# A change to a kernel

A Trainium2 kernel in raw Bass. Each change is traced through the code before it is run; then its result is given, and at the end why.

## The inputs

From the reference program:

~~~python
kernel_name = 'mk_adj_preln_d1_adj_r2_6f2ef9'
~~~

The reference program's inputs, by name, type and shape:

~~~text
x: float32 [16, 512, 384]
adj: float32 [16, 512, 512]
L0_gnn_Wl: float32 [2, 384, 384]
L0_gnn_bl: float32 [2, 384]
L0_gnn_Ws: float32 [2, 384, 384]
L0_gnn_bs: float32 [2, 384]
L0_gnn_Wr: float32 [2, 384, 384]
L0_gnn_br: float32 [2, 384]
L0_gnn_ln_w: float32 [2, 384]
L0_gnn_ln_b: float32 [2, 384]
~~~

## The kernel

This version passes the check below. Parts that the changes do not touch are left out, as marked.

~~~python
from contextlib import ExitStack
import concourse.bass as bass
from concourse import mybir
F32 = mybir.dt.float32
F32R = mybir.dt.float32r
# ... lines 6 to 12 stand in the diff
    assert pairs > 2
    TILES = n_rows // P
    KB = dim // P
    EXT = dim + 2
    LINE = 64
    HW_ROW = -(-EXT * 4 // LINE) * (LINE // 4)
    scale = 1.0 / float(dim) ** 0.5
    STEPS = 2 * layers
    assert (TILES, layers) == (4, 2)
# ... lines 22 to 30 stand in the diff
    SCORED = [slice(0, 3), slice(1, 4), slice(2, 4), slice(0, 4, 3)]
    OFF_BLOCKS = [slice(1, 3), slice(2, 4), slice(3, 4), slice(0, 1)]
# ... lines 33 to 35 left out
    EIGHT = (8, 8, 8, 8)
    FOUR = (4, 4, 4, 4)
    THREE = (3, 3, 3, 3)
    ONE = (1, 1, 1, 1)
    N_P = (12, 12, 12, 12)
    N_E = (0, 0, 4, 4)
    N_M = (0, 0, 1, 1)
    N_Z = (4, 4, 0, 0)
    N_HT = (0, 3, 3, 0)
# ... lines 45 to 47 left out
    LEAD_T = KB
    ctx = ExitStack()
    with ctx:
        def sb(name, shape, dt=F32):
            return ctx.enter_context(nc.sbuf_tensor(name, shape, dt))
        def sem(name):
            return ctx.enter_context(nc.semaphore(name))
        w_hi = sb("w_hi", [P, layers, KB, 3 * dim], F32R)
        w_lo = sb("w_lo", [P, layers, KB, 3 * dim], F32R)
        ht_hi = sb("ht_hi", [P, 2, KB, n_rows], F32R)
        ht_lo = sb("ht_lo", [P, 2, KB, n_rows], F32R)
        et_hi = sb("et_hi", [P, TILES, n_rows], F32R)
        et_lo = sb("et_lo", [P, TILES, n_rows], F32R)
        hw_hi = sb("hw_hi", [P, TILES, 2, HW_ROW], F32R)
        hw_lo = sb("hw_lo", [P, TILES, 2, dim], F32R)
        dg = sb("dg", [P, 2, 2, 2, P], F32R)
        e_sb = sb("e_sb", [P, TILES, n_rows])
        adj_sb = [sb(f"adj_{g}", [P, TILES, n_rows]) for g in "ab"]
        x_sb = [sb(f"x_{g}", [P, TILES, dim]) for g in "ab"]
        x_norm = sb("x_norm", [P, TILES, dim])
# ... lines 68 to 74 stand in the diff
        ident = sb("ident", [P, P])
        tri = sb("tri", [P, 2, P])
        diag_junk = sb("diag_junk", [P, TILES, P])
        hs = sb("hs", [P, TILES, EXT])
        minus_half = sb("minus_half", [P, TILES])
# ... lines 80 to 87 left out
        mv = sb("mv", [P, TILES, 2])
        var_eps = sb("var_eps", [P, TILES])
# ... lines 90 to 103 stand in the diff
        max_done = sem("max_done")
        exp_done = sem("exp_done")
# ... lines 106 to 111 left out
        p_freed = sem("p_freed")
# ... lines 113 to 116 left out
        t_ready = sem("t_ready")
# ... lines 118 to 120 left out
        hw_lo_done = sem("hw_lo_done")
        ht_f32_done = sem("ht_f32_done")
        ht_hi_done = sem("ht_hi_done")
        ht_lo_done = sem("ht_lo_done")
        x_stats_done = sem("x_stats_done")
        x_rstd_done = sem("x_rstd_done")
        x_shift_done = sem("x_shift_done")
        x_norm_act_done = sem("x_norm_act_done")
# ... lines 129 to 137 left out
        z_done = sem("z_done")
        centred = sem("centred")
        affine_done = sem("affine_done")
# ... lines 141 to 146 stand in the diff
        vec_loaded = sem("vec_loaded")
        col_loaded = sem("col_loaded")
# ... lines 149 to 151 left out
        w_lo1_done = sem("w_lo1_done")
# ... lines 153 to 155 left out
        XS = 2 * TILES + 1
        X_ACT = 2
        def at(it, s, count, per):
            return it * sum(per) + (sum(per[:s]) + count)
        def place(it, s, unit):
            return it * len(ALL_UNITS) + sum(len(ORDERS[r]) for r in range(s)) + ORDERS[s].index(unit)
        def bank(it, s, *unit):
            return rot_ps[place(it, s, unit) % ROT]
# ... lines 164 to 167 left out
                body(it, it == 0, it == pairs - 1)
        def blocks(columns, which):
# ... lines 170 to 180 stand in the diff
            def load_w(c):
                layer, kb = chunks[c]
                sp.dma_start(w_stages[c], w_t[layer, kb * P:(kb + 1) * P, :]).then_inc(w_loaded[c], 16)
            def load_bias(layer):
# ... lines 185 to 190 stand in the diff
                load_w(c)
# ... lines 192 to 223 stand in the diff
                    if not last:
                        sp.dma_start(x_sb[g][:, :, :], rows(x, it * 2 + (2 + g))).then_inc(x_loaded[g], 16)
            all_pairs(pair)
            sp.wait_ge(out_stored, 16 * (n_graphs * TILES + 1))
        @block.tensor
        def _(pe):
            def products(dst, pairs_of_operands, first=True, last=True):
                n = len(pairs_of_operands)
                for m, (a_hi, a_lo, b_hi, b_lo) in enumerate(pairs_of_operands):
                    pe.matmul(dst, a_hi, b_hi, start=first and m == 0, stop=False)
                    pe.matmul(dst[:, 0:b_lo.shape[1]], a_hi, b_lo, start=False, stop=False)
                    done = pe.matmul(dst, a_lo, b_hi, start=False, stop=last and m == n - 1)
                return done
            pe.wait_ge(zeros_done, 1)
            for _ in range(5):
                pe.matmul(rot_ps[0][:, :], diag_junk[:, 0, :], flat(diag_junk, 0, n_rows), start=True, stop=True)
            pe.wait_ge(consts, 8)
            pe.wait_ge(x_norm_dve_done, TILES - X_ACT)
            pe.wait_ge(x_norm_act_done, X_ACT)
            for db in range(KB):
                for t in range(TILES):
                    done = pe.transpose(rot_ps[(db - KB) % ROT][:, t * P:(t + 1) * P],
                                        x_norm[:, t, db * P:(db + 1) * P], ident[:, :])
                done.then_inc(t_ready, 1)
            def step(it, s, first, last):
                final = last and s == STEPS - 1
                cur, layer = s % 2, s // 2
                a_t = [ht_hi[:, cur], ht_lo[:, cur]]
                def wait_bank(*unit):
# ... lines 253 to 256 left out
                    if before[0] == "P":
                        pe.wait_ge(p_freed, at(turn, r, p_count(*before[1:]), N_P))
                    elif before[0] == "T":
                        pe.wait_ge(ht_lo_done, LEAD_T + at(turn, r, before[1] + 1, THREE))
                    else:
                        pe.wait_ge(m_copied, at(turn, r, 1, N_M))
                def scores(t):
                    pe.wait_ge(c_freed, at(it, s, t + 1, FOUR) - TILES)
                    lo, hi = t * P, (t + 1) * P
                    which = SCORED[t]
                    products(blocks(u_ps[t][:, :], which),
                             [(a_t[0][:, kb, lo:hi], a_t[1][:, kb, lo:hi],
                               blocks(a_t[0][:, kb, :], which), blocks(a_t[1][:, kb, :], which))
                              for kb in range(KB)]).then_inc(u_raw, 1)
                def project(t, n):
                    wait_bank("P", t, n)
                    lo, hi = t * P, (t + 1) * P
                    cols = slice(n * dim, (n + 1) * dim)
                    products(bank(it, s, "P", t, n)[:, 0:dim],
                             [(a_t[0][:, kb, lo:hi], a_t[1][:, kb, lo:hi],
                               w_hi[:, layer, kb, cols], w_lo[:, layer, kb, cols])
                              for kb in range(KB)]).then_inc(p_ready, 1)
                def mirror(t):
                    pe.wait_ge(off_copied, at(it, s, (4, 2, 3, 4)[t], N_OFF))
                    for column, source in MIRRORED[t]:
                        done = pe.transpose(u_ps[t][:, column * P:(column + 1) * P],
# ... lines 283 to 293 stand in the diff
                    wait_bank("M")
                    for t in range(TILES):
                        done = pe.transpose(bank(it, s, "M")[:, t * P:(t + 1) * P],
                                            neg_max[:, t:t + 1].to_broadcast([P, P]), ident[:, :])
                    done.then_inc(m_ready, 1)
                def attend(i):
                    dst = u_ps[i][:, 0:EXT]
                    lo, hi = i * P, (i + 1) * P
                    for m, j in enumerate(j for j in range(TILES) if j != i):
                        if i == 0:
                            pe.wait_ge(et_lo_done, at(it, s, j + 1, FOUR))
                            pe.wait_ge(hw_lo_done, at(it, s, 2 * j + 2, EIGHT))
                        n = int(j < i)
                        products(dst, [(et_hi[:, j, lo:hi], et_lo[:, j, lo:hi],
                                        hw_hi[:, j, n, 0:EXT], hw_lo[:, j, n, :])], first=m == 0, last=False)
                    pe.wait_ge(dg_done, at(it, s, 2 * (i + 1), N_DG))
                    products(dst, [(dg[:, i % 2, 0, n, :], dg[:, i % 2, 1, n, :],
                                    hw_hi[:, i, n, 0:EXT], hw_lo[:, i, n, :])
                                   for n in range(2)], first=False).then_inc(c_ready, 1)
                def first_scores():
                    for kb in range(KB):
                        pe.wait_ge(ht_lo_done, kb + 1)
                        for t in range(TILES):
                            lo, hi, which = t * P, (t + 1) * P, SCORED[t]
                            done = products(blocks(u_ps[t][:, :], which),
                                            [(a_t[0][:, kb, lo:hi], a_t[1][:, kb, lo:hi],
                                              blocks(a_t[0][:, kb, :], which), blocks(a_t[1][:, kb, :], which))],
                                            first=kb == 0, last=kb == KB - 1)
                            if kb == KB - 1:
                                done.then_inc(u_raw, 1)
                if first and s == 0:
                    first_scores()
                else:
                    pe.wait_ge(ht_lo_done, LEAD_T + at(it, s, 0, THREE))
                    for t in range(TILES):
                        scores(t)
                if first and s == 0:
                    pe.wait_ge(w_lo0_done, KB)
                if first and s == 2:
                    pe.wait_ge(w_lo1_done, KB)
# ... lines 334 to 337 left out
                for what in ORDERS[s][2:]:
                    if what[0] == "P":
# ... lines 340 to 370 stand in the diff
                act.activation(ht_hi[:, 0, db, :], rot_ps[(db - KB) % ROT][:, :], ACT.Relu).then_inc(ht_hi_done, 1)
            for c in range(1, KB):
                round_w(c)
            def step(it, s, first, last):
                final = last and s == STEPS - 1
                layer = s // 2
                def copy_off(t):
# ... lines 378 to 380 left out
                    act.activation(u_off[:, OFF_AT[t] * P:OFF_AT[t] * P + width],
                                   u_ps[t][:, first_block * P:first_block * P + width],
                                   ACT.Copy).then_inc(off_copied, 1)
                def exp(t):
                    if layer == 0:
                        act.wait_ge(u_full, at(it, s, MIRROR_ORDER.index(t) + 1, FOUR))
                        act.activation(u_ps[t][:, :], u_ps[t][:, :], ACT.Exp, scale=scale,
# ... lines 388 to 391 left out
                def row_sum(t):
                    act.wait_ge(max_done, at(it, s, t + 1, N_E))
                    act.activation(e_sb[:, t, :], u_ps[t][:, :], ACT.Exp, bias=neg_max[:, t:t + 1],
                                   scale=scale, accum_out=z_sum[:, s % 2, t:t + 1]).then_inc(row_sum_done, 1)
                def copy_max():
                    act.wait_ge(m_ready, at(it, s, 1, N_M))
                    act.activation(m_rows, bank(it, s, "M")[:, :], ACT.Copy).then_inc(m_copied, 1)
                def round_proj(t):
                    for n in range(2):
                        act.wait_ge(p_freed, at(it, s, p_count(t, n), N_P))
                        act.activation(hw_hi[:, t, n, 0:dim], proj[:, t % 2, n, :], ACT.Copy).then_inc(hw_hi_done, 1)
                def round_e(i):
                    act.wait_ge(masked, at(it, s, i + 1, FOUR))
                    act.activation(et_hi[:, i, :], e_sb[:, i, :], ACT.Copy).then_inc(et_hi_done, 1)
                def normalise(before):
                    act.wait_ge(shift_done, at(it, before, 1, N_SHIFT))
                    if before == 0:
                        act.wait_ge(out_stored, it * 128 + 16)
# ... lines 410 to 421 stand in the diff
                                   scale=gamma_t[:, db:db + 1]).then_inc(ht_f32_done, 1)
                    act.wait_ge(ht_f32_done, at(it, s, db + 1, N_HT))
                    act.activation(ht_hi[:, parity, db, :], ht_f32[:, db, :], ACT.Copy).then_inc(ht_hi_done, 1)
# ... lines 425 to 428 left out
                if layer == 0:
# ... lines 430 to 434 left out
                    round_e(0)
                    round_e(1)
# ... lines 437 to 444 stand in the diff
                    round_proj(0)
                    copy_max()
                    exp(0)
                    exp(1)
                    round_proj(1)
                    exp(2)
# ... lines 451 to 474 stand in the diff
                    round_w(KB + 2)
            all_pairs(lambda it, first, last: [step(it, s, first, last) for s in range(STEPS)])
        @block.vector
# ... lines 478 to 505 stand in the diff
                                         in1=ht_hi[:, 0, db, :].bitcast(F32), op0=ALU.max,
                                         op1=ALU.subtract).then_inc(ht_lo_done, 1)
            for c in range(1, KB):
                dve.wait_ge(w_hi_done, c + 1)
                dve.tensor_tensor(w_lo[:, 0, c, :], w_stages[c], w_hi[:, 0, c, :].bitcast(F32),
                                  ALU.subtract).then_inc(w_lo0_done, 1)
            dve.wait_ge(w_lo0_done, KB)
            dve.wait_ge(zeros_done, 1)
            dve.wait_ge(consts, 6)
# ... lines 515 to 522 stand in the diff
                                      accum_out=neg_max[:, t:t + 1]).then_inc(max_done, 1)
                def mask(t):
# ... lines 525 to 527 left out
                    dve.tensor_tensor(e_sb[:, t, :], u_ps[t][:, :], adj_sb[g][:, t, :],
                                      ALU.mult).then_inc(masked, 1)
                def e_low(i):
                    dve.wait_ge(et_hi_done, at(it, s, i + 1, FOUR))
                    dve.tensor_tensor(et_lo[:, i, :], e_sb[:, i, :], et_hi[:, i, :].bitcast(F32),
                                      ALU.subtract).then_inc(et_lo_done, 1)
                def shift_scores(t):
# ... lines 535 to 537 left out
                    dve.scalar_tensor_tensor(out=u_ps[t][:, :], in0=u_ps[t][:, :], scalar=scale, in1=m_rows,
                                             op0=ALU.mult, op1=ALU.add).then_inc(shifted, 1)
                def diagonal(t):
                    dve.wait_ge(masked, at(it, s, t + 1, FOUR))
                    dve.scalar_tensor_tensor(out=diag_junk[:, t, :], in0=e_sb[:, t, t * P:(t + 1) * P],
                                             scalar=1.0, in1=ident[:, :], op0=ALU.mult, op1=ALU.mult,
                                             accum_out=e_diag[:, t:t + 1]).then_inc(diag_done, 1)
                def evacuate(t, n):
                    if first and s in (0, 2) and (t, n) == (0, 0):
                        dve.wait_ge(bias_loaded[layer], 48)
                    dve.wait_ge(p_ready, at(it, s, p_count(t, n), N_P))
                    if n == 2:
                        if t == 0 and s in (1, 2):
                            dve.wait_ge(z_done, at(it, s, 0, N_Z))
                        dst = hs[:, t, 0:dim]
                    else:
                        if t >= 2:
                            dve.wait_ge(hw_lo_done, at(it, s, 2 * t + (n - 3), EIGHT))
                        dst = proj[:, t % 2, n, :]
                    dve.tensor_tensor(dst, bank(it, s, "P", t, n)[:, 0:dim], bias[:, layer, n, :],
                                      ALU.add).then_inc(p_freed, 1)
                def h_low(db):
# ... lines 560 to 571 stand in the diff
                    dve.wait_ge(den_done, at(it, s, nth, ONE))
                    dve.scalar_tensor_tensor(out=den_eps[:, cols], in0=den[:, cols], scalar=1e-12,
                                             in1=den[:, cols], op0=ALU.mult, op1=ALU.mult).then_inc(den_eps_done, 1)
                def variance(cols, nth, aggregated):
                    dve.wait_ge(den_eps_done, at(it, s, nth, ONE))
                    dve.wait_ge(aggr_done, at(it, s, aggregated, FOUR))
                    dve.tensor_tensor(var_eps[:, cols], mv[:, cols, 1], den_eps[:, cols], ALU.add).then_inc(var_done, 1)
                def centre(i):
                    if i == 0 and s == 3:
                        dve.wait_ge(out_stored, it * 128 + 16 * (1 + TILES))
                    if i == 0 and first and s == 2:
                        dve.wait_ge(vec_loaded, 32)
                    dve.scalar_tensor_tensor(out=z[:, i, :], in0=hs[:, i, 0:dim], scalar=mv[:, i, 0:1],
                                             in1=gamma[:, :], op0=ALU.subtract,
                                             op1=ALU.mult).then_inc(centred, 1)
                def affine(t):
                    dve.wait_ge(centred, at(it, s, t + 1, N_E))
                    dve.scalar_tensor_tensor(out=z[:, t, :], in0=z[:, t, :], scalar=rstd[:, t:t + 1],
                                             in1=beta[:, :], op0=ALU.mult,
                                             op1=ALU.add).then_inc(affine_done, 1)
                def add_x(t):
                    if t == 0:
                        dve.wait_ge(x_loaded[g], it * 16 + 16)
                    dve.wait_ge(affine_done, at(it, s, t + 1, N_E))
                    dve.scalar_tensor_tensor(out=z[:, t, :], in0=z[:, t, :], scalar=0.0,
                                             in1=x_sb[g][:, t, :], op0=ALU.max,
                                             op1=ALU.add).then_inc(final_done, 1)
# ... lines 599 to 604 stand in the diff
                    dve.wait_ge(c_ready, at(it, s, i + 1, FOUR))
                    dve.scalar_tensor_tensor(out=hs[:, i, 0:dim + 1], in0=hs[:, i, 0:dim + 1],
                                             scalar=e_diag[:, i:i + 1], in1=u_ps[i][:, 0:dim + 1], op0=ALU.mult,
                                             op1=ALU.add).then_inc(c_freed, 1)
                    if i > 0 and not final:
                        aggregate(i - 1)
                    dve.wait_ge(c_freed, at(it, s, i + 1, FOUR))
# ... lines 612 to 617 stand in the diff
                    evacuate(0, 1)
                    mask(1)
                    mask(2)
                    evacuate(1, 0)
# ... lines 622 to 641 stand in the diff
                        row_max(t)
                    evacuate(0, 1)
                    evacuate(1, 0)
                    evacuate(1, 1)
                    shift_scores(0)
                    shift_scores(1)
                    evacuate(2, 0)
                    shift_scores(2)
                    shift_scores(3)
                    mask(0)
# ... lines 652 to 671 stand in the diff
                    evacuate(1, 2)
                    evacuate(2, 2)
                    e_low(3)
# ... lines 675 to 686 stand in the diff
                        dve.wait_ge(stats_done, at(it, s, i + 1, FOUR))
                        aggregate(i)
# ... lines 689 to 698 left out
                for i in range(TILES):
                    finish(i)
# ... lines 701 to 718 stand in the diff
                                             op0=ALU.mult, op1=ALU.mult).then_inc(shift_done, 1)
                    return
# ... lines 721 to 723 left out
                for t in range(TILES):
                    affine(t)
# ... lines 726 to 733 stand in the diff
            pool.memset(ident[:, :], 0.0).then_inc(consts, 1)
            pool.memset(tri[:, :, :], 1.0).then_inc(consts, 1)
            pool.memset(minus_half[:, :], -0.5).then_inc(consts, 1)
            pool.wait_ge(consts, 3)
            pool.affine_select(out=ident[:, :], in_=ident[:, :], compare_op=ALU.not_equal, fill=1.0,
                               base=0, pattern=[[-1, P]], channel_multiplier=1).then_inc(consts, 1)
            pool.affine_select(out=tri[:, 0, :], in_=tri[:, 0, :], compare_op=ALU.is_gt, fill=0.0,
                               base=0, pattern=[[-1, P]], channel_multiplier=1).then_inc(consts, 1)
# ... lines 742 to 753 stand in the diff
            def split_w(c):
                pool.wait_ge(w_hi_done, c + 1)
                pool.tensor_tensor(w_lo[:, 1, c - KB, :], w_stages[c], w_hi[:, 1, c - KB, :].bitcast(F32),
                                   ALU.subtract).then_inc(w_lo1_done, 1)
            def step(it, s, first, last):
                final = last and s == STEPS - 1
                def set_ones():
                    pool.memset(hs[:, :, dim:EXT], 1.0).then_inc(ones_done, 1)
                def proj_low(t):
                    for n in range(2):
                        pool.wait_ge(hw_hi_done, at(it, s, 2 * t + (n + 1), EIGHT))
                        pool.tensor_tensor(hw_lo[:, t, n, :], proj[:, t % 2, n, :],
                                           hw_hi[:, t, n, 0:dim].bitcast(F32), ALU.subtract).then_inc(hw_lo_done, 1)
                def triangles(i):
                    if i >= 2:
                        pool.wait_ge(c_ready, at(it, s, i - 1, FOUR))
                    for part, src in enumerate((et_hi, et_lo)):
# ... lines 771 to 774 left out
                        block_t = src[:, i, i * P:(i + 1) * P].bitcast(F32)
                        pool.tensor_tensor(dg[:, i % 2, part, :, :], block_t.unsqueeze(1).to_broadcast([P, 2, P]),
                                           tri[:, :, :], ALU.mult).then_inc(dg_done, 1)
                def rstd_of(cols, nth):
                    pool.wait_ge(var_done, at(it, s, nth, ONE))
                    pool.tensor_tensor(rstd[:, cols], var_eps[:, cols], minus_half[:, cols],
# ... lines 781 to 795 stand in the diff
                    proj_low(3)
                    triangles(0)
                    triangles(1)
                if first and s == 1:
                    split_w(KB + 1)
                def close_tile(i):
                    cols = slice(i, i + 1)
                    pool.wait_ge(c_freed, at(it, s, i + 1, FOUR))
                    pool.tensor_scalar(den[:, cols], z_sum[:, s % 2, cols], 1e-10, hs[:, i, dim:dim + 1],
                                       ALU.mult, ALU.add).then_inc(den_done, 1)
                    pool.wait_ge(den_done, at(it, s, i + 1, ONE))
                    pool.tensor_scalar(den_eps[:, cols], den[:, cols], 1e-12, den[:, cols],
                                       ALU.mult, ALU.mult).then_inc(den_eps_done, 1)
                    pool.wait_ge(den_eps_done, at(it, s, i + 1, ONE))
                    pool.wait_ge(aggr_done, at(it, s, i + 1, FOUR))
                    pool.tensor_tensor(var_eps[:, cols], mv[:, cols, 1], den_eps[:, cols], ALU.add).then_inc(var_done, 1)
                    rstd_of(cols, i + 1)
                if final:
# ... lines 814 to 821 left out
                if first and s == 0:
                    split_w(KB)
# ... lines 824 to 831 stand in the diff
    import concourse.bacc as bacc
# ... lines 833 to 839 stand in the diff
        "ln_w0_t": np.transpose(np.reshape(L0_gnn_ln_w[0], (-1, P))),
        "ln_b0_t": np.transpose(np.reshape(L0_gnn_ln_b[0], (-1, P))),
    }
    arrays, args = {}, {}
    for name, value in data.items():
        a = np.ascontiguousarray(value)
        arrays[f"{name}_dram"] = a
        args[name] = nc.dram_tensor(f"{name}_dram", a.shape, mybir.dt.from_np(a.dtype), kind="ExternalInput").ap()
    args["out"] = nc.dram_tensor("out_dram", x.shape, F32, kind="ExternalOutput").ap()
    build_digcn(nc, **args)
    result = run_bass_kernel_spmd(nc, [arrays], core_ids=[0])
    return result.results[0]["out_dram"]
~~~

## The check

Each version is built for the chip and then run in the instruction-level simulator with its race detector on. The run must end, and the outputs must be finite and agree with the reference within bounds. A version can fail by a data race, a semaphore race, a deadlock, NaN or inf, wrong values, a read of memory that it has not written, or a refusal by the build. The simulator fills memory that was never written with NaN and refuses most reads of bytes that still belong to an earlier tile.

## Change 1, to the kernel above

~~~diff
--- before.py
+++ after.py
@@ -6,7 +6,7 @@
 ALU = mybir.AluOpType
 ACT = mybir.ActivationFunctionType
 P = 128
-def build_digcn(nc, x, adj_t, w_t, bl, bs, br, ln_w, ln_b, ln_w0_t, ln_b0_t, out):
+def build_digcn(nc, x, x_t, adj_t, w_t, bl, bs, br, ln_w, ln_b, ln_w0_t, ln_b0_t, out):
     n_graphs, n_rows, dim = x.shape
     layers = w_t.shape[0]
     pairs = n_graphs // 2
@@ -22,9 +22,9 @@
     PROJ = [(t, n) for t in range(TILES) for n in range(2)]
     SELF = [(t, 2) for t in range(TILES)]
     TURN = [("T", db) for db in range(KB)]
-    UNITS_0 = [("P", *p) for p in PROJ + SELF] + TURN
-    UNITS_1 = [("P", *p) for p in PROJ[:4]] + [("M",)] + [("P", *p) for p in PROJ[4:] + SELF] + TURN
-    ORDERS = [UNITS_0, UNITS_0, UNITS_1, UNITS_1]
+    UNITS_0 = [("P", *p) for p in PROJ + SELF]
+    UNITS_1 = [("P", *p) for p in PROJ[:4]] + [("M",)] + [("P", *p) for p in PROJ[4:] + SELF]
+    ORDERS = [UNITS_0, UNITS_0 + TURN, UNITS_1 + TURN, UNITS_1]
     P_ORDER = PROJ + SELF
     ROT = 4
     ALL_UNITS = [(s, u) for s in range(STEPS) for u in ORDERS[s]]
@@ -68,7 +68,7 @@
         z = sb("z", [P, TILES, dim])
         proj = sb("proj", [P, 2, 2, dim])
         u_off = sb("u_off", [P, 6 * P])
-        w_stage = sb("w_stage", [P, 3 * dim])
+        xt_sb = sb("xt_sb", [P, KB, n_rows])
         bias = sb("bias", [P, layers, 3, dim])
         gamma = sb("gamma", [P, dim])
         beta = sb("beta", [P, dim])
@@ -90,14 +90,16 @@
         rstd = sb("rstd", [P, TILES])
         shift = sb("shift", [P, TILES])
         x_stats = sb("x_stats", [P, TILES, 6])
-        x_mv = sb("x_mv", [P, TILES, 2])
+        x_mv = sb("x_mv", [P, 2, 2, TILES])
         x_var_eps = sb("x_var_eps", [P, TILES])
-        x_rstd = sb("x_rstd", [P, TILES])
         x_shift = sb("x_shift", [P, TILES])
         u_ps = [ctx.enter_context(nc.psum_tensor(f"u_ps{t}", [P, n_rows], F32)) for t in range(TILES)]
         rot_ps = [ctx.enter_context(nc.psum_tensor(f"rot_ps{t}", [P, n_rows], F32)) for t in range(ROT)]
+        rows_dram = nc.dram_tensor("rows_dram", [2, 2 * n_rows], F32, kind="Internal").ap()
+        mean_b = x_norm[:, :, :].rearrange("p t n -> p (t n)")[:, 0:n_rows]
+        rstd_b = x_norm[:, :, :].rearrange("p t n -> p (t n)")[:, n_rows:2 * n_rows]
         m_rows = u_off[:, 0:n_rows]
-        ht_f32 = x_norm[:, :, :].rearrange("p t n -> p (t n)").rearrange("p (k n) -> p k n", n=n_rows)
+        ht_f32 = proj[:, :, :, :].rearrange("p a b d -> p (a b d)").rearrange("p (k n) -> p k n", n=n_rows)
         u_raw = sem("u_raw")
         u_full = sem("u_full")
         off_copied = sem("off_copied")
@@ -141,6 +143,11 @@
         final_done = sem("final_done")
         x_first = [sem(f"x_first_{t}") for t in range(TILES)]
         x_norm_loaded = sem("x_norm_loaded")
+        x_rows_stored = sem("x_rows_stored")
+        x_rows_spread = sem("x_rows_spread")
+        xt_loaded = sem("xt_loaded")
+        xt_centred = sem("xt_centred")
+        xt_scaled = sem("xt_scaled")
         x_loaded = [sem(f"x_loaded_{g}") for g in "ab"]
         adj_loaded = [sem(f"adj_loaded_{g}") for g in "ab"]
         bias_loaded = [sem(f"bias_loaded_{layer}") for layer in range(layers)]
@@ -170,11 +177,12 @@
             return columns.rearrange("p (b c) -> p b c", c=P)[:, which, :]
         def rows(dram, graph):
             return dram[graph].rearrange("(t p) n -> p t n", p=P)
+        def stat_rows(dram, graph):
+            return dram[graph].rearrange("(p t) n -> p t n", t=TILES)
         def flat(tile, lo, hi):
             return tile[:, :, :].rearrange("p t n -> p (t n)")[:, lo:hi]
         chunks = [(layer, kb) for layer in range(layers) for kb in range(KB)]
-        w_stages = [flat(e_sb, 0, 3 * dim), flat(z, 0, 3 * dim), w_stage[:, :]]
-        w_stages += [w_stage[:, :]] * KB
+        w_stages = [flat(e_sb, 0, 3 * dim), flat(z, 0, 3 * dim)] + [flat(x_sb[1], 0, 3 * dim)] * (1 + KB)
         block = ctx.enter_context(nc.Block())
         @block.sync
         def _(sp):
@@ -185,6 +193,18 @@
                 for n, vec in enumerate((bl, br, bs)):
                     sp.dma_start(bias[:, layer, n, :],
                                  vec[layer:layer + 1, :].to_broadcast([P, dim])).then_inc(bias_loaded[layer], 16)
+            def load_stat_rows(graph):
+                sp.dma_start(x_norm[:, :, :], stat_rows(x, graph)).then_inc(x_norm_loaded, 16)
+            def load_xt(graph):
+                sp.dma_start(xt_sb[:, :, :], x_t[graph].rearrange("(k p) n -> p k n", p=P)).then_inc(xt_loaded, 16)
+            def store_x_rows(graph):
+                sp.wait_ge(x_rstd_done, graph + 1)
+                sp.dma_start(rows_dram[graph % 2].rearrange("(q p t) -> p q t", q=2, t=TILES),
+                             x_mv[:, graph % 2, :, :]).then_inc(x_rows_stored, 16)
+            def spread_x_rows(graph):
+                sp.wait_ge(x_rows_stored, 16 * graph)
+                sp.dma_start(flat(x_norm, 0, 2 * n_rows),
+                             rows_dram[graph % 2:graph % 2 + 1, :].to_broadcast([P, 2 * n_rows])).then_inc(x_rows_spread, 16)
             for t in range(0, TILES, 2):
                 sp.dma_start(x_norm[:, t, :], rows(x, 0)[:, t, :]).then_inc(x_first[t], 16)
             for c in range(KB):
@@ -192,32 +212,51 @@
             load_bias(0)
             sp.dma_start(adj_sb[0][:, :, :], rows(adj_t, 0)).then_inc(adj_loaded[0], 16)
             sp.wait_ge(t_ready, KB)
-            sp.dma_start(x_norm[:, :, :], rows(x, 1)).then_inc(x_norm_loaded, 16)
+            load_stat_rows(1)
+            load_xt(1)
             sp.dma_start(gamma_t[:, :], ln_w0_t[:, :]).then_inc(col_loaded, 16)
             sp.dma_start(beta_t[:, :], ln_b0_t[:, :]).then_inc(col_loaded, 16)
             sp.dma_start(adj_sb[1][:, :, :], rows(adj_t, 1)).then_inc(adj_loaded[1], 16)
             load_bias(1)
             sp.dma_start(gamma[:, :], ln_w[1:2, :].to_broadcast([P, dim])).then_inc(vec_loaded, 16)
             sp.dma_start(beta[:, :], ln_b[1:2, :].to_broadcast([P, dim])).then_inc(vec_loaded, 16)
-            for g in range(2):
-                sp.dma_start(x_sb[g][:, :, :], rows(x, g)).then_inc(x_loaded[g], 16)
+            sp.dma_start(x_sb[0][:, :, :], rows(x, 0)).then_inc(x_loaded[0], 16)
             sp.wait_ge(w_lo0_done, KB)
             load_w(KB)
+            store_x_rows(1)
+            spread_x_rows(1)
             def pair(it, first, last):
+                next_a, next_b = it * 2 + 2, it * 2 + 3
+                if not last:
+                    sp.wait_ge(xt_scaled, KB * (next_a - 1))
+                    load_stat_rows(next_a)
+                    sp.wait_ge(ht_lo_done, LEAD_T + at(it, 0, KB, THREE))
+                    load_xt(next_a)
                 if first:
-                    for c in range(1, KB):
-                        sp.wait_ge(w_lo1_done, c)
-                        load_w(KB + c)
+                    sp.wait_ge(w_lo1_done, 1)
+                    load_w(KB + 1)
+                if not last:
+                    sp.wait_ge(x_stats_done, next_a * XS + TILES)
+                    load_stat_rows(next_b)
+                    store_x_rows(next_a)
+                    store_x_rows(next_b)
+                    spread_x_rows(next_a)
+                if first:
+                    sp.wait_ge(w_lo1_done, 2)
+                    load_w(KB + 2)
+                    sp.wait_ge(w_lo1_done, KB)
+                    sp.dma_start(x_sb[1][:, :, :], rows(x, 1)).then_inc(x_loaded[1], 16)
                 for g in range(2):
                     s = 2 + g
                     if not last:
                         sp.wait_ge(masked, at(it, s, TILES, FOUR))
                         sp.dma_start(adj_sb[g][:, :, :], rows(adj_t, it * 2 + (2 + g))).then_inc(adj_loaded[g], 16)
                         if g == 0:
+                            sp.wait_ge(xt_scaled, KB * next_a)
+                            spread_x_rows(next_b)
+                        else:
                             sp.wait_ge(ht_lo_done, LEAD_T + at(it, s, KB, THREE))
-                        else:
-                            sp.wait_ge(t_ready, LEAD_T + at(it, s, KB, THREE))
-                        sp.dma_start(x_norm[:, :, :], rows(x, it * 2 + (2 + g))).then_inc(x_norm_loaded, 16)
+                            load_xt(next_b)
                     for t in range(TILES):
                         sp.wait_ge(final_done, it * (2 * TILES) + (TILES * g + t + 1))
                         sp.dma_start(rows(out, it * 2 + g)[:, t, :], z[:, t, :]).then_inc(out_stored, 16)
@@ -283,11 +322,10 @@
                                             u_off[:, source * P:(source + 1) * P], ident[:, :])
                     done.then_inc(u_full, 1)
                 def turn_h(db):
-                    src = z if s in (1, 2) else x_norm
                     wait_bank("T", db)
                     for t in range(TILES):
                         done = pe.transpose(bank(it, s, "T", db)[:, t * P:(t + 1) * P],
-                                            src[:, t, db * P:(db + 1) * P], ident[:, :])
+                                            z[:, t, db * P:(db + 1) * P], ident[:, :])
                     done.then_inc(t_ready, 1)
                 def spread_max():
                     pe.wait_ge(max_done, at(it, s, TILES, N_E))
@@ -340,31 +378,27 @@
                         project(*what[1:])
                     elif what[0] == "M":
                         spread_max()
-                    elif not final:
+                    else:
                         if what[1] == 0:
-                            if s in (1, 2):
-                                pe.wait_ge(z_done, at(it, s, 0, N_Z))
-                            else:
-                                nth = it * 2 + (2 if s == 0 else 3)
-                                pe.wait_ge(x_norm_act_done, X_ACT + TILES * (nth - 1))
+                            pe.wait_ge(z_done, at(it, s, 0, N_Z))
                         turn_h(what[1])
                 for i in range(TILES):
                     attend(i)
             all_pairs(lambda it, first, last: [step(it, s, first, last) for s in range(STEPS)])
         @block.scalar
         def _(act):
-            def x_normalise(count, tiles):
-                act.wait_ge(x_shift_done, count)
-                for t in tiles:
+            def x_normalise_first():
+                act.wait_ge(x_shift_done, 1)
+                for t in range(X_ACT):
                     act.activation(x_norm[:, t, :], x_norm[:, t, :], ACT.Identity, bias=x_shift[:, t:t + 1],
-                                   scale=x_rstd[:, t:t + 1]).then_inc(x_norm_act_done, 1)
+                                   scale=x_mv[:, 0, 1, t:t + 1]).then_inc(x_norm_act_done, 1)
             def round_w(c):
                 layer, kb = chunks[c]
                 act.wait_ge(w_loaded[c], 16)
                 act.activation(w_hi[:, layer, kb, :], w_stages[c], ACT.Copy).then_inc(w_hi_done, 1)
             for t in range(1, TILES, 2):
                 act.dma_start(x_norm[:, t, :], rows(x, 0)[:, t, :]).then_inc(x_first[t], 16)
-            x_normalise(1, range(X_ACT))
+            x_normalise_first()
             round_w(0)
             for db in range(KB):
                 act.wait_ge(t_ready, db + 1)
@@ -410,12 +444,15 @@
                     for t in range(TILES):
                         act.activation(z[:, t, :], hs[:, t, 0:dim], ACT.Identity, bias=shift[:, t:t + 1],
                                        scale=rstd[:, t:t + 1]).then_inc(z_done, 1)
+                def round_x(db):
+                    graph = it * 2 + (1 if s == 0 else 2)
+                    act.wait_ge(xt_scaled, KB * (graph - 1) + (db + 1))
+                    act.activation(ht_hi[:, 1 - s % 2, db, :], xt_sb[:, db, :], ACT.Copy).then_inc(ht_hi_done, 1)
                 def round_h(db):
-                    act.wait_ge(t_ready, LEAD_T + at(it, s, db + 1, THREE))
+                    act.wait_ge(t_ready, LEAD_T + at(it, s, db + 1, N_HT))
                     src, parity = bank(it, s, "T", db)[:, :], 1 - s % 2
-                    if s in (0, 3):
-                        act.activation(ht_hi[:, parity, db, :], src, ACT.Relu).then_inc(ht_hi_done, 1)
-                        return
+                    if db == 0:
+                        act.wait_ge(hw_lo_done, at(it, s, 2 * TILES, EIGHT))
                     if first and s == 1 and db == 0:
                         act.wait_ge(col_loaded, 32)
                     act.activation(ht_f32[:, db, :], src, ACT.Relu, bias=beta_t[:, db:db + 1],
@@ -437,8 +474,6 @@
                     round_proj(1)
                     round_e(2)
                     round_e(3)
-                    if s == 0 and not first:
-                        x_normalise(it * 2 + 2, range(0, 2))
                 else:
                     for t in range(TILES):
                         row_sum(t)
@@ -451,24 +486,16 @@
                     round_e(0)
                     exp(3)
                     round_e(1)
-                    if s == STEPS - 1 and not last:
-                        x_normalise(it * 2 + 3, range(0, 2))
                 if first and s == 1:
                     round_w(KB + 1)
                 round_proj(2)
                 if layer == 1:
                     round_e(2)
                     round_e(3)
-                if s == 0 and not first:
-                    x_normalise(it * 2 + 2, range(2, TILES))
-                elif s == STEPS - 1 and not last:
-                    x_normalise(it * 2 + 3, range(2, TILES))
                 round_proj(3)
-                if first and s == 0:
-                    x_normalise(2, range(TILES))
                 if not final:
                     for db in range(KB):
-                        round_h(db)
+                        round_h(db) if s in (1, 2) else round_x(db)
                 if first and s == 0:
                     round_w(KB)
                 if first and s == 1:
@@ -478,28 +505,29 @@
         def _(dve):
             def x_statistics(t):
                 dve.bn_stats(x_stats[:, t, :], x_norm[:, t, :]).then_inc(x_stats_done, 1)
-            def x_variance(count):
+            def x_variance(graph):
+                dve.wait_ge(x_stats_done, graph * XS + TILES)
                 for t in range(TILES):
-                    dve.bn_aggr(x_mv[:, t, :], x_stats[:, t, :]).then_inc(x_stats_done, 1)
-                dve.wait_ge(x_stats_done, (count - 1) * XS + 2 * TILES)
-                dve.tensor_scalar(x_var_eps[:, :], x_mv[:, :, 1], 1e-5, None, ALU.add).then_inc(x_stats_done, 1)
-            def x_shift_of(count):
-                dve.wait_ge(x_rstd_done, count)
-                dve.scalar_tensor_tensor(out=x_shift[:, :], in0=x_mv[:, :, 0], scalar=-1.0, in1=x_rstd[:, :],
+                    dve.bn_aggr(x_mv[:, graph % 2, :, t], x_stats[:, t, :]).then_inc(x_stats_done, 1)
+                dve.wait_ge(x_stats_done, graph * XS + 2 * TILES)
+                if graph > 0:
+                    dve.wait_ge(x_rstd_done, graph)
+                dve.tensor_scalar(x_var_eps[:, :], x_mv[:, graph % 2, 1, :], 1e-5, None,
+                                  ALU.add).then_inc(x_stats_done, 1)
+            def x_normalise_first():
+                dve.wait_ge(x_rstd_done, 1)
+                dve.scalar_tensor_tensor(out=x_shift[:, :], in0=x_mv[:, 0, 0, :], scalar=-1.0, in1=x_mv[:, 0, 1, :],
                                          op0=ALU.mult, op1=ALU.mult).then_inc(x_shift_done, 1)
-            def x_normalise_rest():
+                dve.wait_ge(x_shift_done, 1)
                 for t in range(X_ACT, TILES):
-                    dve.tensor_scalar(x_norm[:, t, :], x_norm[:, t, :], x_rstd[:, t:t + 1], x_shift[:, t:t + 1],
+                    dve.tensor_scalar(x_norm[:, t, :], x_norm[:, t, :], x_mv[:, 0, 1, t:t + 1], x_shift[:, t:t + 1],
                                       ALU.mult, ALU.add).then_inc(x_norm_dve_done, 1)
             dve.memset(diag_junk[:, :, :], 0.0).then_inc(zeros_done, 1)
             for t in range(TILES):
                 dve.wait_ge(x_first[t], 16)
                 x_statistics(t)
-            dve.wait_ge(x_stats_done, TILES)
-            x_variance(1)
-            x_shift_of(1)
-            dve.wait_ge(x_shift_done, 1)
-            x_normalise_rest()
+            x_variance(0)
+            x_normalise_first()
             for db in range(KB):
                 dve.wait_ge(ht_hi_done, db + 1)
                 dve.scalar_tensor_tensor(out=ht_lo[:, 0, db, :], in0=rot_ps[(db - KB) % ROT][:, :], scalar=0.0,
@@ -515,8 +543,16 @@
             def step(it, s, first, last):
                 final = last and s == STEPS - 1
                 g, layer = s % 2, s // 2
-                early = first and s == 0
-                ahead = None if last else {2: it * 2 + 3, 3: it * 2 + 4}.get(s)
+                next_a, next_b = it * 2 + 2, it * 2 + 3
+                def x_stats_of(graph, tiles):
+                    if tiles[0] == 0:
+                        dve.wait_ge(x_norm_loaded, 16 * graph)
+                    for t in tiles:
+                        x_statistics(t)
+                def x_scale(graph, db):
+                    dve.wait_ge(xt_centred, KB * (graph - 1) + (db + 1))
+                    dve.scalar_tensor_tensor(out=xt_sb[:, db, :], in0=xt_sb[:, db, :], scalar=0.0, in1=rstd_b,
+                                             op0=ALU.max, op1=ALU.mult).then_inc(xt_scaled, 1)
                 def row_max(t):
                     dve.wait_ge(u_full, at(it, s, MIRROR_ORDER.index(t) + 1, FOUR))
                     dve.tensor_scalar(e_sb[:, t, :], u_ps[t][:, :], -scale, None, ALU.mult, ALU.min,
@@ -560,12 +596,9 @@
                     dve.wait_ge(ht_hi_done, LEAD_T + at(it, s, db + 1, THREE))
                     parity = 1 - s % 2
                     hi = ht_hi[:, parity, db, :].bitcast(F32)
-                    if s in (0, 3):
-                        dve.scalar_tensor_tensor(out=ht_lo[:, parity, db, :], in0=bank(it, s, "T", db)[:, :], scalar=0.0,
-                                                 in1=hi, op0=ALU.max, op1=ALU.subtract).then_inc(ht_lo_done, 1)
-                    else:
-                        dve.tensor_tensor(ht_lo[:, parity, db, :], ht_f32[:, db, :], hi,
-                                          ALU.subtract).then_inc(ht_lo_done, 1)
+                    src = ht_f32 if s in (1, 2) else xt_sb
+                    dve.tensor_tensor(ht_lo[:, parity, db, :], src[:, db, :], hi,
+                                      ALU.subtract).then_inc(ht_lo_done, 1)
                 def denominator(cols, nth):
                     dve.scalar_tensor_tensor(out=den[:, cols], in0=z_sum[:, s % 2, cols], scalar=1e-10,
                                              in1=hs[:, cols, dim], op0=ALU.mult, op1=ALU.add).then_inc(den_done, 1)
@@ -599,6 +632,7 @@
                 def finish(i):
                     if i == 0:
                         dve.wait_ge(diag_done, at(it, s, TILES, FOUR))
+                        dve.wait_ge(p_freed, at(it, s, 3 * TILES, N_P))
                         dve.wait_ge(ones_done, at(it, s, 1, ONE))
                     else:
                         dve.wait_ge(stats_done, at(it, s, i, FOUR))
@@ -612,6 +646,12 @@
                     dve.bn_stats(stats[:, i, :], hs[:, i, 0:dim]).then_inc(stats_done, 1)
                 def aggregate(i):
                     dve.bn_aggr(mv[:, i, :], stats[:, i, :]).then_inc(aggr_done, 1)
+                if first and s == 0:
+                    x_stats_of(1, range(TILES))
+                    x_variance(1)
+                if s == 1 and not last:
+                    x_stats_of(next_a, range(TILES))
+                    x_variance(next_a)
                 if layer == 0:
                     evacuate(0, 0)
                     mask(0)
@@ -622,20 +662,25 @@
                     mask(3)
                     e_low(0)
                     evacuate(1, 1)
+                    if s == 1 and not last:
+                        x_stats_of(next_b, range(0, 2))
                     e_low(1)
                     e_low(2)
                     evacuate(2, 0)
-                    if early:
-                        dve.wait_ge(x_norm_loaded, 16)
-                        x_statistics(0)
+                    if s == 1 and not last:
+                        x_stats_of(next_b, range(2, TILES))
                     e_low(3)
+                    if s == 1 and not last:
+                        x_variance(next_b)
                     diagonal(0)
                     evacuate(2, 1)
-                    if early:
-                        x_statistics(1)
                     diagonal(1)
                     diagonal(2)
                     diagonal(3)
+                    evacuate(3, 0)
+                    evacuate(3, 1)
+                    for t in range(TILES):
+                        evacuate(t, 2)
                 else:
                     evacuate(0, 0)
                     for t in range(TILES):
@@ -652,20 +697,10 @@
                     evacuate(2, 1)
                     mask(1)
                     mask(2)
-                if early:
-                    x_statistics(2)
-                    x_statistics(3)
-                    dve.wait_ge(x_stats_done, XS + TILES)
-                evacuate(3, 0)
-                if early:
-                    x_variance(2)
-                if layer == 1:
+                    evacuate(3, 0)
                     mask(3)
                     e_low(0)
-                evacuate(3, 1)
-                if early:
-                    x_shift_of(2)
-                if layer == 1:
+                    evacuate(3, 1)
                     e_low(1)
                     evacuate(0, 2)
                     e_low(2)
@@ -675,12 +710,12 @@
                     evacuate(3, 2)
                     for t in range(TILES):
                         diagonal(t)
-                else:
-                    for t in range(TILES):
-                        evacuate(t, 2)
-                if not final:
+                if s in (1, 2):
                     for db in range(KB):
                         h_low(db)
+                if s == 0:
+                    for db in range(KB):
+                        x_scale(next_a - 1, db)
                 if final:
                     for i in range(TILES):
                         finish(i)
@@ -701,18 +736,16 @@
                     if layer == 1 and 0 < i < TILES - 1:
                         dve.wait_ge(aggr_done, at(it, s, i, FOUR))
                         centre(i - 1)
-                    if ahead is not None and i in (1, 2):
-                        if i == 1:
-                            dve.wait_ge(x_norm_loaded, (ahead - 1) * 16)
-                        x_statistics(2 * i - 2)
-                        x_statistics(2 * i - 1)
+                    if s in (0, 3) and i < 2:
+                        for db in ((0,), (1, 2))[i]:
+                            h_low(db)
+                    if s == 2 and not last and i in (1, 2):
+                        for db in ((0, 1), (2,))[i - 1]:
+                            x_scale(next_a, db)
                 dve.wait_ge(stats_done, at(it, s, TILES, FOUR))
                 denominator(slice(0, TILES), 1)
                 aggregate(TILES - 1)
                 variance(slice(0, TILES), 1, TILES)
-                if ahead is not None:
-                    dve.wait_ge(x_stats_done, (ahead - 1) * XS + TILES)
-                    x_variance(ahead)
                 if layer == 0:
                     dve.wait_ge(rstd_done, at(it, s, 1, ONE))
                     dve.scalar_tensor_tensor(out=shift[:, :], in0=mv[:, :, 0], scalar=-1.0, in1=rstd[:, :],
@@ -726,8 +759,6 @@
                     if t > 0:
                         add_x(t - 1)
                 add_x(TILES - 1)
-                if ahead is not None:
-                    x_shift_of(ahead)
             all_pairs(lambda it, first, last: [step(it, s, first, last) for s in range(STEPS)])
         @block.gpsimd
         def _(pool):
@@ -742,12 +773,18 @@
             pool.affine_select(out=tri[:, 1, :], in_=tri[:, 1, :], compare_op=ALU.is_gt, fill=0.0,
                                base=0, pattern=[[1, P]], channel_multiplier=-1).then_inc(consts, 1)
             pool.memset(rstd[:, :], 0.0).then_inc(out_stored, 16)
-            def x_rstd_of(count):
-                pool.wait_ge(x_stats_done, count * XS)
-                pool.tensor_tensor(x_rstd[:, :], x_var_eps[:, :], minus_half[:, :], ALU.pow).then_inc(x_rstd_done, 1)
+            def x_rstd_of(graph):
+                pool.wait_ge(x_stats_done, (graph + 1) * XS)
+                pool.tensor_tensor(x_mv[:, graph % 2, 1, :], x_var_eps[:, :], minus_half[:, :],
+                                   ALU.pow).then_inc(x_rstd_done, 1)
+            def x_centre(graph):
+                pool.wait_ge(xt_loaded, 16 * graph)
+                pool.wait_ge(x_rows_spread, 16 * graph)
+                for db in range(KB):
+                    pool.tensor_tensor(xt_sb[:, db, :], xt_sb[:, db, :], mean_b, ALU.subtract).then_inc(xt_centred, 1)
             pool.memset(hw_hi[:, :, :, dim:dim + 1].bitcast(F32), 1.0).then_inc(consts, 1)
             pool.memset(hw_hi[:, :, :, dim + 1:EXT].bitcast(F32), 0.0).then_inc(consts, 1)
-            x_rstd_of(1)
+            x_rstd_of(0)
             pool.wait_ge(w_hi_done, 1)
             pool.tensor_tensor(w_lo[:, 0, 0, :], w_stages[0], w_hi[:, 0, 0, :].bitcast(F32),
                                ALU.subtract).then_inc(w_lo0_done, 1)
@@ -781,15 +818,23 @@
                                        ALU.pow).then_inc(rstd_done, 1)
                 if not (first and s == 0):
                     pool.wait_ge(den_done, at(it, s, 0, ONE))
+                if first and s == 0:
+                    x_rstd_of(1)
+                if s == 1 and not last:
+                    x_rstd_of(it * 2 + 2)
                 proj_low(0)
                 set_ones()
                 proj_low(1)
+                if s == 0:
+                    x_centre(it * 2 + 1)
+                if s == 2 and not last:
+                    x_centre(it * 2 + 2)
                 if s < 2:
                     triangles(0)
                     proj_low(2)
-                    if first and s == 0:
-                        x_rstd_of(2)
                     triangles(1)
+                    if s == 1 and not last:
+                        x_rstd_of(it * 2 + 3)
                     proj_low(3)
                 else:
                     proj_low(2)
@@ -824,8 +869,6 @@
                 if first and s == 1:
                     split_w(KB + 2)
                 rstd_of(slice(0, TILES), 1)
-                if s >= 2 and not last:
-                    x_rstd_of(it * 2 + (s + 1))
             all_pairs(lambda it, first, last: [step(it, s, first, last) for s in range(STEPS)])
 def kernel(x, adj, L0_gnn_Wl, L0_gnn_bl, L0_gnn_Ws, L0_gnn_bs, L0_gnn_Wr, L0_gnn_br, L0_gnn_ln_w, L0_gnn_ln_b):
     import numpy as np
@@ -833,7 +876,7 @@
     from concourse.bass_utils import run_bass_kernel_spmd
     nc = bacc.Bacc("TRN2", target_bir_lowering=False, num_devices=1)
     data = {
-        "x": x, "adj_t": np.transpose(adj, (0, 2, 1)),
+        "x": x, "x_t": np.transpose(x, (0, 2, 1)), "adj_t": np.transpose(adj, (0, 2, 1)),
         "w_t": np.transpose(np.concatenate((L0_gnn_Wl, L0_gnn_Wr, L0_gnn_Ws), axis=1), (0, 2, 1)),
         "bl": L0_gnn_bl, "bs": L0_gnn_bs, "br": L0_gnn_br,
         "ln_w": L0_gnn_ln_w, "ln_b": L0_gnn_ln_b,
~~~

### Trace

1. Hunks in order.
 - Signature: `x_t` is added.
 - Orders: `TURN` stays only in steps 1 and 2. Bank rotation changes.
 - Buffers: `w_stage` is dropped, `xt_sb` is new; `x_mv` becomes [P,2,2,TILES]; `x_rstd` is dropped; `rows_dram`, `mean_b` and `rstd_b` are new; `ht_f32` moves from `x_norm` to `proj`.
 - Semaphores: `x_rows_stored`, `x_rows_spread`, `xt_loaded`, `xt_centred`, `xt_scaled`.
 - Weight stages: chunks 2 to 5 go to `x_sb[1]`.
 - SP: four helpers, a new prelude, a new `pair`.
 - PE: `turn_h` reads only `z`; the step 0 and 3 waits are gone.
 - ACT: `round_x`, a `hw_lo_done` wait in `round_h`, fewer `x_normalise` calls.
 - DVE: statistics by graph, `x_scale`, moved `h_low`, `evacuate` regrouped.
 - Pool: `x_rstd_of`, `x_centre`.
 - Host: `x_t` is passed.

2. Rotation. Take KB=3, dim=384, n_rows=512. The orders have 12, 15, 16 and 13 units, in all 56, a multiple of 4, so banks repeat per pair. The lead transposes use banks 1, 2, 3. `first_scores` waits `ht_lo_done` up to 3 before any project on them. The T wait keeps `THREE` because `h_low` still increments three times in every nonfinal step; `t_ready` now uses `N_HT` = (0,3,3,0), matching the remaining turns. These counts agree. Lines 253 to 256 are left out.

3. Layout. `stat_rows` uses "(p t) n", so partition p, slot t is row 4p+t. `store_x_rows` writes "(q p t) -> p q t" from `x_mv[:, graph % 2, :, :]`, so row n's mean lands at n and its rstd at 512+n. The spread puts them in `x_norm` [0:512] and [512:1024], the `mean_b` and `rstd_b` views. `xt_sb` columns are row n. `x_scale` gives max(x-mean,0)*rstd, equal to the old relu of the normalised value since rstd is positive. Values are right.

4. Space. Large buffers: w 55296, ht 24576, et 16384, hw 12800+12288, dg 4096, e_sb 8192, adj 16384, x_sb 12288, x_norm, z, proj and xt_sb 6144 each, u_off 3072, bias 9216, gamma and beta 3072, ident 512, tri 1024, diag_junk 2048, hs 6176. The sum is 212000 bytes against about 208 KiB. The visible small tensors are 16 to 96 bytes each; with lines 80 to 87 left out they plausibly come to 500 to 800 bytes. It is tight, but no overflow is shown.

5. Does `ht_f32` over `proj` collide? 2*2*384 = 3*512 = 1536 elements. ACT writes it after `act.wait_ge(hw_lo_done, at(it, s, 2 * TILES, EIGHT))`, so Pool's last read of `proj` is over. The next `evacuate` write waits `p_ready`, behind PE's wait on the full `ht_lo_done`, hence after `h_low` has read it. Closed both ways.

6. Does the first pair hang? DVE starts step 0 with `x_stats_of(1)`, `x_variance(1)` (needs `x_rstd_done` 1, from the Pool prelude). Pool does `x_rstd_of(1)` at 18. SP, after `w_lo0_done` 3, loads chunk 3, stores rows 1 at `x_rstd_done` 2, and spreads. Pool's `x_centre(1)` follows `proj_low(1)`; DVE has evacuated what that needs before `x_scale`. ACT `round_x` follows; DVE `h_low(0)` comes after `finish(0)`, which needs no new ht. Step 0 ends.

7. Step 1, it=0. SP: `xt_scaled` 3, load rows of graph 2; `ht_lo_done` 6, `load_xt(2)`; `w_lo1_done` 1 (Pool, step 0), chunk 4; `x_stats_done` 22, load rows of graph 3. DVE `x_variance(2)` needs `x_rstd_done` 2, then `x_variance(3)` needs 3, given by Pool's `x_rstd_of(2)` at the step head. Pool's `x_rstd_of(3)` waits 36, reached when `x_variance(3)` ends, before `proj_low(3)`. No cycle. Chunk 5 then waits `w_lo1_done` 2 from `split_w(KB + 1)`, reachable.

8. Are `x_norm` overwrites guarded? Load 2 comes after `xt_scaled` 3 (which implies centring). Load 3 comes after all four `bn_stats` of graph 2. Spread 2 comes after `x_rstd_done` 4, so graph 3's statistics are finished. Spread 3 comes after `xt_scaled` 6. Closed.

9. Is each wait on a shared DMA semaphore unambiguous? `xt_loaded`, `x_norm_loaded` and `x_rows_spread` have one DMA in flight at a time: each next issue waits for a consumer of the previous one. `x_rows_stored` differs. SP issues `store_x_rows(next_a)`, `store_x_rows(next_b)`, `spread_x_rows(next_a)` consecutively.

10. Values for it=0. Store 1 completed earlier, because spread 1 waited 16, so the count is 16. Store 2 issues at `x_rstd_done` 3, store 3 at `x_rstd_done` 4. The wait between them concerns Pool's rstd; nothing waits for store 2. Both add 16 to `x_rows_stored`, total 48. Then spread 2 runs `sp.wait_ge(x_rows_stored, 16 * graph)` with graph=2, that is 32. Store 3's 16 increments alone bring 16 to 32, as does a mixture such as 8 and 8.

11. Does the shared SP queue order the two stores? The Trainium skill's DMA page says completion is not FIFO per issuing engine, and that two DMAs in flight on one semaphore let an earlier wait pass on the later one's increments; it asks for one semaphore per in-flight slot. So the wait of 32 can be met by different increments, and spread 2 may read `rows_dram[0]` before store 2 has landed. The time gap between the two issues makes this unlikely in practice but orders nothing.

12. Does any other wait cover it? Spread 3 waits 48, the total, but comes later. Before spread 2, SP's remaining waits (`x_rstd_done`, `x_stats_done`) come from Pool and DVE and do not depend on store 2. The surrounding code avoids this shape: `x_first` has one semaphore per tile, `w_loaded[c]` one per chunk, `bias_loaded` and `col_loaded` are waited at their totals, and `out_stored` is waited with all issued stores counted. The pattern repeats at it=1, with 64 waited while 80 is possible.

13. Remaining places. The `x_mv` slot 1 rewrite for graph 3 comes after store 1 was observed through the spread, centre and scale chain. Chunk 3 reuses `x_sb[1]` after `w_lo0_done` 3; chunks 4 and 5 after `w_lo1_done` 1 and 2; x graph 1 loads after 3. `round_x` in step 0 writes ht parity 1, last read by PE in the previous step 3, before the `u_full` that ACT consumed. These close.

14. Weighing. Arithmetic, layout, slot reuse and progress hold. The one open fault is `x_rows_stored`: two outstanding stores with a wait below their total, in every pair but the last. The same fault underlies a possible data race on `rows_dram`, but the ambiguous wait is met first. The forecast is a semaphore race; the doubt is whether the detector treats DMAs of one queue as ordered.

Verdict before the run: it fails with a semaphore race (chance of passing: 17 in 100).

### Result

The version failed with a semaphore race.

~~~text
SemaphoreRace: SP (I-92) waits for semaphore $146 x_rows_stored >= 32, which can be met by SP (I-88) (incremented it to 32) and also by SP (I-90) (incremented it to 48): on hardware the wait may pass after either.
~~~

## Trying a fix

Steps 9 to 12 found this: I-88 and I-90 are the stores of graphs 2 and 3, raising `x_rows_stored` to 32 and 48, and I-92 is the wait of spread 2. A repair can count only the row's own store. One semaphore per `graph % 2` does so; moving spread 2 ahead would lose its cover by `x_rstd_done` 4.

~~~diff
--- before.py
+++ after.py
@@ -144,5 +144,5 @@
         x_first = [sem(f"x_first_{t}") for t in range(TILES)]
         x_norm_loaded = sem("x_norm_loaded")
-        x_rows_stored = sem("x_rows_stored")
+        x_rows_stored = [sem(f"x_rows_stored_{g}") for g in "ab"]
         x_rows_spread = sem("x_rows_spread")
         xt_loaded = sem("xt_loaded")
@@ -201,7 +201,7 @@
                 sp.wait_ge(x_rstd_done, graph + 1)
                 sp.dma_start(rows_dram[graph % 2].rearrange("(q p t) -> p q t", q=2, t=TILES),
-                             x_mv[:, graph % 2, :, :]).then_inc(x_rows_stored, 16)
+                             x_mv[:, graph % 2, :, :]).then_inc(x_rows_stored[graph % 2], 16)
             def spread_x_rows(graph):
-                sp.wait_ge(x_rows_stored, 16 * graph)
+                sp.wait_ge(x_rows_stored[graph % 2], 16 * ((graph + 1) // 2))
                 sp.dma_start(flat(x_norm, 0, 2 * n_rows),
                              rows_dram[graph % 2:graph % 2 + 1, :].to_broadcast([P, 2 * n_rows])).then_inc(x_rows_spread, 16)
~~~

Graphs 1, 3, 5 count on one semaphore and 2, 4 on the other, so `(graph + 1) // 2` gives 1, 1, 2, 2, 3, the exact total on each. A store reuses its semaphore only after the spread of its predecessor has waited. The additions are one semaphore and no SBUF bytes. The doubt is a second fault that the early stop hid, in the reused `x_norm`, `xt_sb` or `proj`, or in values; steps 5 and 8 find `proj` and `x_norm` closed, and step 3 finds the values right. Chance of passing: 82 in 100.

The patched version passed the check.

The run confirms that splitting `x_rows_stored` by `graph % 2` removes the semaphore race and that nothing else stops the version in this check; the patched version was not run on a chip. The patch cures the fault: each wait now equals the total issued on its semaphore. It keeps both stores in flight and the whole change, and costs one more semaphore. Raising the wait of spread 2 to the total, 48 for it=0, would also remove the ambiguity, but spread 2 would then wait for store 3 as well.

## Why change 1 failed

The rule that decides is from the Trainium skill's DMA page: completion is not FIFO per issuing engine, so when two DMAs in flight share a semaphore, a wait for less than their total can pass before the first has landed. Before the change no statistics went through DRAM, so there was no such store to wait for. By the same page a chip could be harmed: spread 2 could broadcast wrong means and rstds. The wait on `x_rstd_done` between the stores gives store 2 some time to land but does not order it; not run on a chip.

The trace in hindsight. The forecast was right, and steps 9 to 11 decided it with the reported value, 32. Step 6 holds: "at 18" rests on XS = 9, and 2*9 = 18. Step 12 holds too: `out_stored, it * 128 + 16 * (1 + TILES)`, which centre waits in step 3, counts the first graph's four stores of the pair, and the second graph's stores come later, after `final_done`, so that wait is the total issued by then. Steps 2 and 4 lean on left-out lines and say so; the patched version, which passed, leaves both the rotation and the buffers as they were. The result settles the doubt about queue order: when it judges a wait on a semaphore that two DMAs in flight share, the detector does not take the earlier one's increments to land before the later one's, even on one queue.

To carry over. When a change puts two DMAs in flight on one semaphore, compare each wait with the total that can have been issued before it passes. If the wait is lower, a later DMA can meet it, unless that DMA's increments are ordered after the wait or after the increments that the wait counts. Give each in-flight slot its own semaphore, or wait for the total.
